# A change to a kernel

A Trainium2 kernel in raw Bass for eight cores. Each change is traced through the code before it is run; then its result is given, and at the end why.

## The inputs

From the reference program:

~~~python
kernel_name = 'mk_recurrent_d1_jaxref_2048_70be0d'
~~~

The reference program's inputs, by name, type and shape, before any split over the cores:

~~~text
L0_attn_x: float32 [4, 4096, 2048]
L0_attn_wq_down: float32 [1536, 2048]
L0_attn_wq_up: float32 [2048, 1536]
L0_attn_wq_rope: float32 [1024, 1536]
L0_attn_q_norm_w: float32 [1536]
L0_attn_wkv_down: float32 [512, 2048]
L0_attn_kv_norm_w: float32 [512]
L0_attn_wkv_up: float32 [4096, 512]
L0_attn_wk_rope: float32 [64, 2048]
L0_attn_wo: float32 [2048, 2048]
L0_ffn_gate_w: float32 [5632, 2048]
L0_ffn_up_w: float32 [5632, 2048]
L0_ffn_down_w: float32 [2048, 5632]
L0_ffn_gate_s: float32 [5632]
L0_ffn_up_s: float32 [5632]
L0_ffn_down_s: float32 [2048]
~~~

## The kernel

This version passes the check below. Parts that the changes do not touch are left out, as marked.

~~~python
import math
import numpy as np
import ml_dtypes
from contextlib import ExitStack
import concourse.bass as bass
import concourse.mybir as mybir
from concourse.bass_utils import run_bass_kernel_spmd
F32 = mybir.dt.float32
BF16 = mybir.dt.bfloat16
AF = mybir.ActivationFunctionType
ALU = mybir.AluOpType
AX = mybir.AxisListType
BF = ml_dtypes.bfloat16
B_, S, D = 4, 4096, 2048
NH, DN, DR, DV = 16, 128, 64, 128
QR, KVR, INTER = 1536, 512, 5632
NDC = D // 128
NRQ = QR // 128
NRKV = KVR // 128
NIC = INTER // 128
SCALE = 1.0 / math.sqrt(DN + DR)
EPS_LN, EPS_RMS = 1e-5, 1e-6
NEG = -1.0e30
THETA = 10000.0
OWN = S // 2
NB = OWN // 128
VS = 132
def _own_rows(par):
    return np.concatenate([np.arange(128) + (2 * i + par) * 128 for i in range(NB)])
def _angles(positions):
    invf = THETA ** (-np.arange(0, DR, 2, dtype=np.float64) / DR)
    ang = np.asarray(positions, dtype=np.float64)[None, :] * invf[:, None]
    return np.cos(ang).astype(np.float32), np.sin(ang).astype(np.float32)
def _tiles(mat, rows, cols):
    r, c = mat.shape
    return np.ascontiguousarray(
        mat.reshape(r // rows, rows, c // cols, cols).transpose(2, 1, 0, 3)
        .reshape(c // cols * rows, r // rows * cols))
def _prep(inputs):
    a = lambda x: np.ascontiguousarray(np.asarray(x, dtype=np.float32))
    w = {}
    w["wqd"] = _tiles(a(inputs["L0_attn_wq_down"]).T, 128, 256)
    w["wkvd"] = _tiles(a(inputs["L0_attn_wkv_down"]).T, 128, KVR)
    ev, od = list(range(0, DR, 2)), list(range(1, DR, 2))
    w["wkr"] = _tiles(a(inputs["L0_attn_wk_rope"])[ev + od + od + ev].T, 128, 128)
    wqr = a(inputs["L0_attn_wq_rope"])
    perm = [h * DR + d for hg in range(4) for z in (ev, od) for h in range(4 * hg, 4 * hg + 4) for d in z]
    w["wqr"] = _tiles(wqr[perm].T, 128, 256)
    kvu = a(inputs["L0_attn_wkv_up"]).reshape(NH, DN + DV, KVR)
# ... lines 50 to 67 left out
    for c in range(8):
# ... lines 69 to 73 left out
        cos, sin = _angles(rows)
        m["csk"] = np.ascontiguousarray(np.concatenate([cos, cos, -sin, sin], axis=0))
        m["csq"] = np.ascontiguousarray(np.concatenate([np.tile(cos[:, :OWN], (4, 1)),
                                                        np.tile(sin[:, :OWN], (4, 1))], axis=0))
        q, k = np.arange(128)[:, None], np.arange(128)[None, :]
        tri = np.where(k <= q, 0.0, NEG)
        far = np.full((128, 128), 0.0 if par == 1 else NEG)
        m["mask"] = np.concatenate([tri, far], axis=1).astype(BF)
        maps.append(m)
        metas.append(own)
    return maps, metas
class KB:
    SEMS = (["ph", "p", "v", "a", "g", "qc", "wa0", "wa1", "wa2", "xb0", "xb1", "xb2", "xst0", "xst1", "cs0", "cs1",
             "kst", "qst0", "qst1", "qst2", "qst3", "wr0", "wr1", "wr2", "wr3", "csq",
             "kv0", "kv1", "kv2", "kv3", "kv4", "kv5", "kv6", "kv7", "wu0", "wu1", "qp0", "qp1",
             "dc0", "dc1", "dc2", "dc3"]
            + [f"t{i}" for i in range(7)] + [f"{k}{z}{q}" for k in ("ot", "ost") for z in range(2) for q in range(4)] + [f"xt{z}{t}" for z in range(4) for t in range(2)] + [f"wq{z}" for z in range(6)]
            + ["cc", "cx0", "cx1", "cy0", "cy1", "cot", "gw0", "gw1", "dw0", "dw1", "dw2", "wo", "x0", "x1", "x2", "out0", "out1", "out2"])
    SELF = -1
    COMPUTE = ("ph", "p", "v", "a", "g")
    LATE = ("dc0", "dc1", "dc2", "dc3", "gw0", "gw1", "cx0", "cx1", "cy0", "cy1", "wr0", "wr1", "wr2", "wr3")
    def __init__(self):
        self.dry = True
        self.n = {s: 0 for s in self.SEMS}
        self.ms = {}
        self.sh = {}
        self.lastwait = {}
    def inc(self, instr, sem, k=1):
        self.n[sem] += k
        if not self.dry:
            instr.then_inc(self.sh[sem], k)
    def mark(self, key, sem):
        if self.dry:
            self.ms[key] = self.n[sem]
    def due(self, eng, sem, val):
        if val is None or val <= 0:
            return None
        k = (id(eng), sem)
        if self.lastwait.get(k, -1) >= val:
            return None
        self.lastwait[k] = val
        return val
    def wait(self, eng, sem, key):
        if self.dry:
            return
        val = self.n[sem] if key == self.SELF else self.ms.get(key)
        val = self.due(eng, sem, val)
        if val is not None:
            eng.wait_ge(self.sh[sem], val)
    def go(self, eng, make, waits, sem, key=None, k=1):
        if self.dry:
            self.n[sem] += k
            if key is not None:
                self.ms[key] = self.n[sem]
            return
        left = []
        for ws, wk in waits:
            val = self.n[ws] if wk == self.SELF else self.ms.get(wk)
            val = self.due(eng, ws, val)
            if val is not None:
                left.append((ws, val))
        for ws, val in left[:-1]:
            eng.wait_ge(self.sh[ws], val)
        instr = make()
        if left:
            instr._wait_ge(self.sh[left[-1][0]], left[-1][1])
        self.inc(instr, sem, k)
class _DryInstr:
    def then_inc(self, *a, **k):
        return self
class DryEng:
    def __getattr__(self, name):
        return lambda *a, **k: _DryInstr()
def r3(ap2d, nchunks):
    return ap2d.rearrange("p (a f) -> p a f", a=nchunks)
LAG = 6
NX = 3
NP, NPT, NS = 5, 7, 3
BORDER = [15, 0, 14, 1, 13, 2, 12, 3, 11, 4, 10, 5, 9, 6, 8, 7]
def build():
    nc = bass.Bass("TRN2", target_bir_lowering=False)
    dt = lambda name, shape, dtype, kind: nc.dram_tensor(name, shape, dtype, kind=kind).ap()
# ... lines 156 to 160 left out
    wqd_d = dt("wqd", [6 * 128, NDC * 256], F32, ein)
# ... lines 162 to 182 left out
    kb = KB()
    SELF = KB.SELF
    with ExitStack() as gctx:
        sbt = lambda n, sh, d: gctx.enter_context(nc.sbuf_tensor(n, sh, d))
# ... lines 187 to 189 left out
        for s in KB.SEMS:
            kb.sh[s] = gctx.enter_context(nc.semaphore("sem_" + s))
# ... lines 192 to 196 left out
        def run_phase(sections):
            came = dict(kb.n)
            def wrap(name, fn):
                def g(e):
                    if not kb.dry and phase_idx[0]:
                        if name == "tensor":
                            for s_ in ("v", "a"):
                                e.wait_ge(kb.sh[s_], came[s_])
                        else:
                            e.wait_ge(kb.sh["ph"], 5 * phase_idx[0])
                    pre = dict(kb.n)
                    fn(e)
                    for s_ in KB.SEMS:
                        if s_ not in KB.COMPUTE and s_ not in KB.LATE and kb.n[s_] != pre[s_]:
                            kb.wait(e, s_, SELF)
                    if own_sem[name]:
                        kb.wait(e, own_sem[name], SELF)
                    kb.inc(e.nop(), "ph")
                return g
            wsecs = [(n_, wrap(n_, f_)) for n_, f_ in sections]
            snap = dict(kb.n)
# ... lines 218 to 227 left out
        sbr = lambda n, sh, d: rctx.enter_context(nc.sbuf_tensor(n, sh, d))
        qraw = sbr("qraw", [128, NRQ * OWN], BF16)
        kro = sbr("kro", [128, S], BF16)
        mix = sbr("mix", [128, 12 * 1024], BF16)
        with ExitStack() as ctx:
            sb = lambda n, sh, d: ctx.enter_context(nc.sbuf_tensor(n, sh, d))
            ps = lambda n, sh, d: ctx.enter_context(nc.psum_tensor(n, sh, d))
            ones = sb("ones", [128, 128], F32)
            wqd = sb("wqd_s", [128, NDC * QR], BF16)
            wkvd = sb("wkvd_s", [128, NDC * KVR], BF16)
            wkr = sb("wkr_s", [128, NDC * 128], BF16)
            qnw = sb("qnw_s", [128, NRQ], F32)
            kvnw = sb("kvnw_s", [128, NRKV], F32)
            xb = [mix[:, i * 4096:(i + 1) * 4096].bitcast(F32) for i in range(NX)]
            xn = [sb(f"xn{i}", [128, D], BF16) for i in range(2)]
            xt = [sb(f"xt{i}", [128, NDC * 256], BF16) for i in range(4)]
            st6 = [sb(f"st6_{i}", [128, 24], F32) for i in range(NX)]
            mv = [sb(f"mv{i}", [128, 2], F32) for i in range(NX)]
            ln = [sb(f"ln{i}", [128, 6], F32) for i in range(NX)]
            sq = [sb(f"sq{i}", [128, 512], F32) for i in range(2)]
            acck = [sb(f"acck{i}", [128, 512], F32) for i in range(2)]
            accq = sb("accq", [128, 512], F32)
            cs = sb("cs", [128, 256], F32)
            nu = sb("nu", [128, 256], F32)
            nr = sb("nr", [128, 256], F32)
            nt = sb("nt", [128, 256], F32)
            rt = sb("rt", [64, 256], F32)
            kvst = sb("kvst", [128, NRKV * 256], BF16)
            sqc = [sb(f"sqc{i}", [128, 2], F32) for i in range(4)]
            ps_kv = [ps(f"ps_kv{i}", [128, 512], F32) for i in range(4)]
            ps_mm = [ps(f"ps_mm{i}", [128, 512], F32) for i in range(3)]
            ps_st = ps("ps_st", [128, 512], F32)
            CSEQ = [8, 9, 0, 10, 1, 11, 2, 12, 3, 13, 4, 14, 5, 15, 6, 7]
            NC = len(CSEQ)
            wqr = [mix[:, i * 3072:(i + 1) * 3072] for i in range(4)]
            LNS = 2 * NC
            def sched():
                ev = []
                for n in range(3):
                    for t in range(2):
                        ev += [("L1", n, t), ("L2", n, t)]
                pend = {}
                for n, c in enumerate(CSEQ):
                    jobs = ([("q", 0), ("q", 1), ("q", 2), ("kv", 0), ("kv", 1), ("kr", 0),
                             ("q", 3), ("q", 4), ("q", 5)] if c < 8 else [("kv", 0), ("kv", 1), ("kr", 0)])
                    todo = []
                    if n + 3 < NC:
                        for t in range(2):
                            todo += [[("L1", n + 3, t)], [("L2", n + 3, t)]]
                    after, pend = pend, {}
                    if c < 8:
                        after.setdefault(7, []).extend([("kb", n), ("kn", n)])
                        after.setdefault(8, []).append(("ka", n))
                        pend = {1: [("qc", n)], 2: [("qd", n)]}
                    else:
                        pend = {1: [("kb", n), ("kn", n)], 2: [("ka", n)]}
                    for j, job in enumerate(jobs):
                        ev.append(("job", n, job))
                        for _ in range(2 if c >= 8 else 1):
                            if todo:
                                ev += todo.pop(0)
                        ev += after.get(j, [])
                    for left in todo:
                        ev += left
                return ev + pend.get(1, []) + pend.get(2, [])
            EV = sched()
            bank_of, gcount = {}, 0
            for ev_ in EV:
                if ev_[0] == "job" and ev_[2][0] != "kv":
                    bank_of[(ev_[1],) + ev_[2]] = gcount
                    gcount += 1
            order_mm = {g: k for k, g in bank_of.items()}
            stat_done, last_stat = {}, []
            for ev_ in EV:
                if ev_[0] in ("kb", "qc"):
                    stat_done[ev_] = last_stat[-1] if last_stat else None
                    last_stat.append(("v", f"a_{ev_[0][0]}u_{ev_[1]}"))
            sq_prev, last_on, q_prev = {}, {}, {}
            for ev_ in EV:
                if ev_[0] == "job" and ev_[2][0] == "q":
                    n, r = ev_[1], ev_[2][1]
                    if r == 0:
                        q_prev[n] = last_on.get("n")
                        last_on["n"] = n
                    else:
                        sq_prev[(n, r)] = last_on.get(r % 2)
                        last_on[r % 2] = f"a_add_{n}_{r}"
            def bank(n, job):
                if job[0] == "kv":
                    return ps_kv[(n % 2) * 2 + job[1]]
                return ps_mm[bank_of[(n,) + job] % 3]
            def a_sync(e):
                def load(tt):
                    row = CSEQ[tt // 2] * 256 + (tt % 2) * 128
                    kb.inc(e.dma_start(out=xb[tt % NX], in_=xk_d[row:row + 128, :]), f"xb{tt % NX}", 16)
                    kb.mark(f"a_x_{tt}", f"xb{tt % NX}")
                def load_cs(n):
                    c = CSEQ[n]
                    kb.wait(e, "v", f"a_kro_{n - 1}")
                    kb.inc(e.dma_start(out=cs[:], in_=csk_d[:, c * 256:(c + 1) * 256]), "cs0", 16)
                    kb.mark(f"a_cs_{n}", "cs0")
                for tt in range(NX):
                    load(tt)
                for out_, in_ in ((i16, i16_d), (mask, mask_d), (qnw, qnw_d), (kvnw, kvnw_d)):
                    kb.inc(e.dma_start(out=out_[:], in_=in_), "qc", 16)
                kb.mark("a_consts", "qc")
                load_cs(0)
                for ev_ in EV:
                    if ev_[0] == "job" and ev_[2] == ("kv", 0) and ev_[1] > 0:
                        load_cs(ev_[1])
                    if ev_[0] != "L2":
                        continue
                    _, n, t = ev_
                    tt = n * 2 + t
                    kb.wait(e, "a", f"a_xn_{n}_{t}")
                    kb.wait(e, "p", f"a_jobs_{n - 4}")
                    kb.wait(e, f"xst{(n // 2) % 2}", f"a_xst_{n - 4}")
                    xt_ = f"xt{n % 4}{t}"
                    kb.inc(e.dma_start_transpose(
                        out=r3(xt[n % 4][:], NDC)[:, :, t * 128:(t + 1) * 128],
                        in_=xn[tt % 2][:]), xt_, 16)
                    kb.mark(f"a_xt_{n}_{t}", xt_)
                    if tt + NX < LNS:
                        load(tt + NX)
            def a_gp(e):
                H = NDC * KVR // 2
                for z in range(2):
                    kb.inc(e.dma_start(out=wkvd[:, z * H:(z + 1) * H], in_=wkvd_d[:, z * H:(z + 1) * H]),
                           "wa0", 16)
                kb.inc(e.dma_start(out=wkr[:], in_=wkr_d), "wa0", 16)
                kb.mark("a_wkv", "wa0")
                H = NDC * 256
                for z in range(6):
                    kb.wait(e, "a", f"a_xn_{(3 + z // 2) // 2}_{(3 + z // 2) % 2}")
                    kb.inc(e.dma_start(out=wqd[:, z * H:(z + 1) * H], in_=wqd_d[z * 128:(z + 1) * 128, :]),
                           f"wq{z}", 16)
                    kb.mark(f"a_wq_{z}", f"wq{z}")
                for ev_ in EV:
                    if ev_[0] == "job":
                        _, n, job = ev_
                        if job == ("kv", 1):
                            kb.go(e, lambda: e.tensor_tensor(acck[1][:], acck[1][:], acck[0][:], ALU.add),
                                  [("a", f"a_sq_{n}_kv_1"), ("g", SELF)], "g")
                            kb.go(e, lambda: e.tensor_tensor(acck[1][:, 0:256], acck[1][:, 0:256],
                                                             acck[1][:, 256:512], ALU.add),
                                  [("g", SELF)], "g", f"a_kadd_{n}")
                        if job[0] != "q" or job[1] == 0:
                            continue
                        r = job[1]
                        kb.go(e, lambda: e.tensor_tensor(accq[:], accq[:], sq[r % 2][:], ALU.add),
                              [("a", f"a_sq_{n}_q_{r}"), ("g", SELF)], "g", f"a_add_{n}_{r}")
                        if r == 2:
                            for t in range(2):
                                kb.wait(e, f"xt{n % 4}{t}", f"a_xt_{n}_{t}")
                            c = CSEQ[n]
                            dst = r3(xnscr[(c // 2) * 128:(c // 2 + 1) * 128, :], NDC)
                            s_ = f"xst{(n // 2) % 2}"
                            kb.wait(e, s_, f"a_xst_{n - 4}")
                            kb.inc(e.dma_start(out=dst[:, :, (c % 2) * 256:(c % 2 + 1) * 256],
                                               in_=r3(xt[n % 4][:], NDC)), s_, 16)
                            kb.mark(f"a_xst_{n}", s_)
                    elif ev_[0] == "ka":
                        n = ev_[1]
                        c = CSEQ[n]
                        kb.wait(e, "v", f"a_ka_{n}")
                        dst = r3(kvscr[(c // 2) * 128:(c // 2 + 1) * 128, :], NRKV)
                        kb.inc(e.dma_start(out=dst[:, :, (c % 2) * 256:(c % 2 + 1) * 256],
                                           in_=r3(kvst[:], NRKV)), "kst", 16)
                        kb.mark(f"a_kst_{n}", "kst")
                    if ev_ == ("L2", NC - 1, 1):
                        kb.wait(e, "a", f"a_xn_{NC - 1}_1")
                        for hg in range(4):
                            kb.inc(e.dma_start(out=wqr[hg], in_=wqr_d[hg * 128:(hg + 1) * 128, :]), f"wr{hg}", 16)
                            kb.mark(f"r_w_{hg}", f"wr{hg}")
            def a_tensor(e):
                kb.wait(e, "wa0", "a_wkv")
                kb.wait(e, "v", "a_ones")
                kb.wait(e, "qc", "a_consts")
                seen_chunk = -1
                for ev_ in EV:
                    if ev_[0] == "job":
# ... lines 409 to 413 left out
                        if job[0] == "q":
                            kb.wait(e, f"wq{job[1]}", f"a_wq_{job[1]}")
                        if job[0] == "kv":
                            kb.wait(e, "v", f"a_ka_{n - 2}")
                        else:
                            pk = order_mm.get(bank_of[(n,) + job] - 3)
                            if pk:
                                kb.wait(e, "v", f"a_ev_{pk}")
                        bk = bank(n, job)
                        X = xt[n % 4]
                        for z in range(1 if job[0] == "kr" else 2):
                            for dc in range(NDC):
                                if job[0] == "kv":
                                    k0 = dc * KVR + (job[1] * 2 + z) * 128
                                    wt = wkvd[:, k0:k0 + 128]
                                elif job[0] == "kr":
                                    wt = wkr[:, dc * 128:(dc + 1) * 128]
                                else:
                                    k0 = job[1] * NDC * 256 + dc * 256 + z * 128
                                    wt = wqd[:, k0:k0 + 128]
                                mm_ = e.matmul(bk[:, z * 256:(z + 1) * 256], wt, X[:, dc * 256:(dc + 1) * 256],
                                               start=(dc == 0), stop=(dc == NDC - 1))
                        kb.inc(mm_, "p")
                        kb.mark(f"a_mm_{n}_{job}", "p")
                        kb.mark(f"a_jobs_{n}", "p")
                    elif ev_[0] in ("kb", "qc"):
                        n = ev_[1]
                        if stat_done[ev_]:
                            kb.wait(e, *stat_done[ev_])
                        if ev_[0] == "kb":
                            kb.wait(e, "g", f"a_kadd_{n}")
                            mm_ = e.matmul(ps_st[:, 0:256], ones[:], acck[1][:, 0:256], start=True, stop=True)
                        else:
                            kb.wait(e, "g", f"a_add_{n}_5")
                            for tt in range(2):
                                for z in range(2):
                                    k0 = z * 256 + tt * 128
                                    mm_ = e.matmul(ps_st[:, tt:tt + 1], accq[:, k0:k0 + 128], ones[:, 0:1],
                                                   start=(z == 0), stop=(z == 1))
                        kb.inc(mm_, "p")
                        kb.mark(f"a_{ev_[0]}_{n}", "p")
            def newton(e, n, tag, cols, out_ap, mul):
                u, w, r0, t2 = (c_[:] for c_ in cols)
                kb.go(e, lambda: e.tensor_tensor(t2, r0, r0, ALU.mult), [("a", f"a_r0_{tag}_{n}"), ("v", SELF)], "v")
                kb.go(e, lambda: e.tensor_tensor(t2, t2, u, ALU.mult), [("v", SELF)], "v")
                kb.go(e, lambda: e.tensor_scalar(t2, t2, -0.5 * mul, 1.5 * mul, ALU.mult, ALU.add), [("v", SELF)], "v")
                kb.go(e, lambda: e.tensor_tensor(out_ap, r0, t2, ALU.mult), [("v", SELF)], "v", f"a_rs_{tag}_{n}")
            def a_vec(e):
                kb.go(e, lambda: e.memset(ones[:], 1.0), [], "v", "a_ones")
                kb.go(e, lambda: e.memset(kro[64:128, :], 0.0), [], "v")
                for ev_ in EV:
                    if ev_[0] == "L1":
                        _, n, t = ev_
                        tt = n * 2 + t
# ... lines 468 to 473 left out
                        kb.go(e, lambda: e.tensor_scalar(ln[sl][:, 0:1], mv[sl][:, 1:2], EPS_LN, None,
                                                         ALU.add, ALU.bypass), [("v", SELF)], "v")
                        kb.go(e, lambda: e.reciprocal(ln[sl][:, 1:2], ln[sl][:, 0:1]),
                              [("v", SELF)], "v", f"a_w1_{n}_{t}")
                    elif ev_[0] == "L2":
                        _, n, t = ev_
                        sl = (n * 2 + t) % NX
                        c_ = lambda i: ln[sl][:, i:i + 1]
                        kb.go(e, lambda: e.scalar_tensor_tensor(c_(3), c_(2), c_(2), c_(0), ALU.mult, ALU.mult),
                              [("a", f"a_r0_{n}_{t}")], "v")
                        kb.go(e, lambda: e.tensor_scalar(c_(3), c_(3), -0.5, 1.5, ALU.mult, ALU.add),
                              [("v", SELF)], "v")
                        kb.go(e, lambda: e.tensor_tensor(c_(4), c_(2), c_(3), ALU.mult), [("v", SELF)], "v")
# ... lines 487 to 489 left out
                    elif ev_[0] == "job":
                        _, n, job = ev_
                        c = CSEQ[n]
                        bk = bank(n, job)
                        if job[0] == "q":
                            kb.wait(e, "qc", "a_consts")
                            r = job[1]
                            dst = r3(qraw[:], NRQ)[:, 2 * r:2 * r + 2, c * 256:(c + 1) * 256]
                            wt = qnw[:, 2 * r:2 * r + 2].unsqueeze(2).broadcast_to([128, 2, 256])
                            kb.go(e, lambda: e.tensor_tensor(dst, r3(bk[:], 2), wt, ALU.mult),
                                  [("a", f"a_sq_{n}_q_{r}")], "v", f"a_ev_{(n,) + job}")
                        elif job[0] == "kr":
                            kb.go(e, lambda: e.tensor_tensor(nt[0:64, :], bk[0:64, 0:256], cs[0:64, :], ALU.mult),
                                  [("p", f"a_mm_{n}_{job}"), ("cs0", f"a_cs_{n}"), ("v", SELF)], "v")
                            kb.go(e, lambda: e.tensor_tensor(rt[:], bk[64:128, 0:256], cs[64:128, :], ALU.mult),
                                  [], "v", f"a_ev_{(n,) + job}")
                            kb.go(e, lambda: e.tensor_tensor(kro[0:64, c * 256:(c + 1) * 256], nt[0:64, :],
                                                             rt[:], ALU.add),
                                  [("v", SELF)], "v", f"a_kro_{n}")
                    elif ev_[0] in ("kb", "qc"):
                        n = ev_[1]
                        u, w, dim, N = ((nu, nr, KVR, 256) if ev_[0] == "kb" else (sqc[0], sqc[1], QR, 2))
                        kb.go(e, lambda: e.tensor_scalar(u[:], ps_st[:, 0:N], 1.0 / dim, EPS_RMS,
                                                         ALU.mult, ALU.add),
                              [("p", f"a_{ev_[0]}_{n}")], "v", f"a_{ev_[0][0]}u_{n}")
                        kb.go(e, lambda: e.reciprocal(w[:], u[:]), [("v", SELF)], "v",
                              f"a_w1_{ev_[0]}_{n}")
                    elif ev_[0] == "qd":
                        n = ev_[1]
                        c = CSEQ[n]
                        newton(e, n, "qc", sqc, scq[:, c * 2:(c + 1) * 2], SCALE)
                    elif ev_[0] == "kn":
                        n = ev_[1]
                        newton(e, n, "kb", (nu, nr, nr, nt), nu[:], 1.0)
                    elif ev_[0] == "ka":
                        n = ev_[1]
                        kb.wait(e, "qc", "a_consts")
                        kb.wait(e, "v", SELF)
                        kb.wait(e, "kst", f"a_kst_{n - 1}")
                        for rc in range(NRKV):
                            src = ps_kv[(n % 2) * 2 + rc // 2][:, (rc % 2) * 256:(rc % 2 + 1) * 256]
                            kb.go(e, lambda: e.scalar_tensor_tensor(
                                kvst[:, rc * 256:(rc + 1) * 256], src, kvnw[:, rc:rc + 1], nu[:],
                                ALU.mult, ALU.mult), [("p", f"a_mm_{n}_{('kv', rc // 2)}")], "v", f"a_ka_{n}")
            def a_scalar(e):
                for ev_ in EV:
                    if ev_[0] == "L1":
                        _, n, t = ev_
                        sl = (n * 2 + t) % NX
                        kb.go(e, lambda: e.activation(ln[sl][:, 2:3], ln[sl][:, 1:2], AF.Sqrt),
                              [("v", f"a_w1_{n}_{t}")], "a", f"a_r0_{n}_{t}")
                    elif ev_[0] == "L2":
                        _, n, t = ev_
                        tt = n * 2 + t
# ... lines 544 to 546 left out
                        kb.go(e, lambda: e.activation(xn[tt % 2][:], xb[tt % NX], AF.Identity,
                                                      bias=ln[tt % NX][:, 5:6], scale=ln[tt % NX][:, 4:5]),
                              [("v", f"a_ln_{n}_{t}")], "a", f"a_xn_{n}_{t}")
                    elif ev_[0] == "job":
                        _, n, job = ev_
                        if job[0] == "kr":
                            continue
                        nm, r = job
                        bk = bank(n, job)
                        if nm == "kv":
                            dst = acck[r]
                            w_ = [("p", f"a_kb_{n - 1}")]
                        elif r == 0:
                            dst = accq
                            w_ = [("p", f"a_qc_{q_prev[n]}")]
                        else:
                            dst = sq[r % 2]
                            w_ = [("g", sq_prev[(n, r)])]
                        kb.go(e, lambda: e.activation(dst[:], bk[:], AF.Square),
                              w_ + [("p", f"a_mm_{n}_{job}")], "a", f"a_sq_{n}_{nm}_{r}")
                    elif ev_[0] in ("kb", "qc"):
                        n = ev_[1]
                        w, r0 = (nr, nr) if ev_[0] == "kb" else (sqc[1], sqc[2])
                        kb.go(e, lambda: e.activation(r0[:], w[:], AF.Sqrt),
                              [("v", f"a_w1_{ev_[0]}_{n}")], "a", f"a_r0_{ev_[0]}_{n}")
            run_phase([("sync", a_sync), ("gpsimd", a_gp), ("tensor", a_tensor),
                       ("vector", a_vec), ("scalar", a_scalar)])
        kvcn = sbr("kvcn", [128, NRKV * S], BF16)
        wups = sbr("wups", [128, 2 * 20 * 128], BF16)
        wup = [wups[:, i * 2560:(i + 1) * 2560] for i in range(2)]
        xc = [qraw[:, i * NDC * 512:(i + 1) * NDC * 512] for i in range(2)]
        oc = qraw[:, 2 * NDC * 512:3 * NDC * 512]
        gw = [kvcn[:, i * 2 * D:i * 2 * D + D] for i in range(2)]
        uw = [kvcn[:, i * 2 * D + D:(i + 1) * 2 * D] for i in range(2)]
        wo = kvcn[:, 4 * D:4 * D + NH * 512]
        def load_wup(e, h, part=None):
            cols = slice(0, 2560) if part is None else slice(part * 256, (part + 1) * 256)
            kb.inc(e.dma_start(out=wup[h % 2][:, cols], in_=wup_d[h * 128:(h + 1) * 128, cols]), f"wu{h % 2}", 16)
            kb.mark(f"b_wu_{h}", f"wu{h % 2}")
        with ExitStack() as ctx:
            sb = lambda n, sh, d: ctx.enter_context(nc.sbuf_tensor(n, sh, d))
            ps = lambda n, sh, d: ctx.enter_context(nc.psum_tensor(n, sh, d))
            cq = sb("cq", [128, OWN], F32)
            sn = sb("sn", [128, OWN], F32)
            rp = [[sb(f"rp{i}_{j}", [128, 512], F32) for j in range(4)] for i in range(2)]
            qst = [[sb(f"qst{i}_{z}", [128, 512], BF16) for z in range(2)] for i in range(2)]
            ps_r = [ps(f"ps_r{i}", [128, 512], F32) for i in range(6)]
            def r_sync(e):
                kb.inc(e.dma_start(out=cq[:], in_=csq_d[0:128, :]), "csq", 16)
                kb.inc(e.dma_start(out=sn[:], in_=csq_d[128:256, :]), "csq", 16)
                kb.mark("r_cs", "csq")
                for c in range(8):
                    kb.inc(e.dma_start(out=r3(kvcn[:], NRKV)[:, :, c * 512:(c + 1) * 512],
                                       in_=r3(kvscr[c * 128:(c + 1) * 128, :], NRKV)), f"kv{c}", 16)
                    kb.mark(f"r_kv_{c}", f"kv{c}")
            def r_gp(e):
                for h in range(2):
                    load_wup(e, h)
                for hg in range(4):
                    for c in range(4):
                        u = hg * 4 + c
                        kb.wait(e, f"qst{(u % 2) * 2}", f"r_st_{u - 2}_0")
                        kb.wait(e, f"qst{(u % 2) * 2 + 1}", f"r_st_{u - 2}_1")
                        R = rp[u % 2]
                        kb.go(e, lambda: e.tensor_tensor(qst[u % 2][0][:], R[0][:], R[1][:], ALU.subtract),
                              [("g", SELF), ("v", f"r_t_{u}")], "g", f"r_o_{u}_0")
                        kb.go(e, lambda: e.tensor_tensor(qst[u % 2][1][:], R[2][:], R[3][:], ALU.add),
                              [("g", SELF)], "g", f"r_o_{u}_1")
            def r_tensor(e):
                for hg in range(4):
# ... lines 617 to 628 left out
            def r_vec(e):
                kb.wait(e, "csq", "r_cs")
                for hg in range(4):
                    for c in range(4):
                        u = hg * 4 + c
                        R = rp[u % 2]
                        cc, ss = cq[:, c * 512:(c + 1) * 512], sn[:, c * 512:(c + 1) * 512]
                        E, O = ps_r[(u % 3) * 2], ps_r[(u % 3) * 2 + 1]
                        kb.wait(e, "g", f"r_o_{u - 2}_1")
                        kb.go(e, lambda: e.tensor_tensor(R[0][:], E[:], cc, ALU.mult), [("p", f"r_mm_{u}_0")], "v")
                        kb.go(e, lambda: e.tensor_tensor(R[3][:], E[:], ss, ALU.mult), [], "v")
                        kb.go(e, lambda: e.tensor_tensor(R[1][:], O[:], ss, ALU.mult), [("p", f"r_mm_{u}_1")], "v")
                        kb.go(e, lambda: e.tensor_tensor(R[2][:], O[:], cc, ALU.mult), [], "v", f"r_t_{u}")
            def r_scalar(e):
                for hg in range(4):
                    for c in range(4):
                        u = hg * 4 + c
                        for z in range(2):
                            s_ = f"qst{(u % 2) * 2 + z}"
                            kb.wait(e, "g", f"r_o_{u}_{z}")
                            kb.inc(e.dma_start(
                                out=qpscr[(hg * 2 + z) * 128:(hg * 2 + z + 1) * 128, c * 512:(c + 1) * 512],
                                in_=qst[u % 2][z][:]), s_, 16)
                            kb.mark(f"r_st_{u}_{z}", s_)
            run_phase([("sync", r_sync), ("gpsimd", r_gp), ("tensor", r_tensor),
                       ("vector", r_vec), ("scalar", r_scalar)])
        with ExitStack() as ctx:
            sb = lambda n, sh, d: ctx.enter_context(nc.sbuf_tensor(n, sh, d))
            ps = lambda n, sh, d: ctx.enter_context(nc.psum_tensor(n, sh, d))
# ... lines 658 to 673 left out
            UNITS = []
# ... lines 675 to 679 left out
            NU = len(UNITS)
            PER_H = NU // NH
            PIECES = []
# ... lines 683 to 685 left out
            NPC = len(PIECES)
            AT = {}
            for k in range(NPC):
                AT.setdefault(1 + k * (PER_H - 3) // NPC, []).append(k)
            LASTU = {h: (h + 1) * PER_H - 1 for h in range(NH)}
            LASTROW = {}
            for n, (h, i, s_, ns, row) in enumerate(UNITS):
                LASTROW[h, row - h * NB] = n
            QUARTERS = {3: (7, 4), 0: (7, 7), 2: (15, 4), 1: (15, 7)}
            def width(i, s_, ns):
                return 512 if s_ < ns - 1 else 128 * (i % 4 + 1)
            def steps():
                ev = [("piece", 0, k) for k in range(NPC)]
                for n in range(NU + LAG + 1):
                    if n >= LAG + 1:
                        ev.append(("merge", n - LAG - 1))
                    if n < NU:
                        ev.append(("S", n))
                    if n >= LAG and n - LAG < NU:
                        ev.append(("PV", n - LAG))
                    if n < NU and UNITS[n][0] + 1 < NH:
                        ev += [("piece", UNITS[n][0] + 1, k) for k in AT.get(n % PER_H, [])]
                return ev
            EV = steps()
# ... lines 710 to 714 left out
            def buf(ev_):
                return ps_s[ring[ev_] % NS]
            def emptied(ev_):
                k = ring[ev_] - NS
                return freed[k] if k >= 0 else None
            def load_gu(e, i, u, part=None):
                cols = slice(0, D) if part is None else slice(part * 512, (part + 1) * 512)
                for dst, src in ((gw[u % 2], gate_d), (uw[u % 2], up_d)):
                    kb.inc(e.dma_start(out=dst[:, cols], in_=src[i * 128:(i + 1) * 128, cols]), f"gw{u % 2}", 16)
                kb.mark(f"c_guw_{u}", f"gw{u % 2}")
            def load_xc(e, g2, z, part, parts):
                w_ = NDC * 512 // parts
                sem = f"c{'xy'[part * 2 // parts]}{z}"
                row, cols = (g2 * 2 + z) * 128, slice(part * w_, (part + 1) * w_)
                kb.inc(e.dma_start(out=xc[z][:, cols], in_=xnscr[row:row + 128, cols]), sem, 16)
                kb.mark(f"c_x_{g2}_{z}_{part * 2 // parts}", sem)
            LASTP = f"b_pc_{NH - 1}_{NPC - 1}"
# ... lines 732 to 760 left out
                def load_qp(h):
                    for z in range(2):
                        row = ((h // 4) * 2 + z) * 128 + 32 * (h % 4)
                        kb.inc(e.dma_start(out=qp[h % 2][z * 32:(z + 1) * 32, :],
                                           in_=qpscr[row:row + 32, :]), f"qp{h % 2}", 16)
                    kb.mark(f"b_qp_{h}", f"qp{h % 2}")
                load_qp(0)
                load_qp(1)
                def store_o(h, quarters):
                    for q in quarters:
                        kb.wait(e, f"ot{h % 2}{q}", f"b_ot_{h}_{q}")
                        kb.inc(e.dma_start(out=oscr[q * 128:(q + 1) * 128, h * 512:(h + 1) * 512],
                                           in_=ot[h % 2][:, q * 512:(q + 1) * 512]), f"ost{h % 2}{q}", 16)
                        kb.mark(f"b_ost_{h}_{q}", f"ost{h % 2}{q}")
# ... lines 775 to 798 left out
            def b_tensor(e):
                for c in range(8):
                    kb.wait(e, f"kv{c}", f"r_kv_{c}")
                for ev_ in EV:
                    if ev_[0] == "piece":
# ... lines 804 to 807 left out
                        W = wup[h % 2]
# ... lines 809 to 830 left out
                    elif ev_[0] == "S":
# ... lines 832 to 839 left out
                        P = r3(buf(ev_)[:], 2)
# ... lines 841 to 855 left out
                    elif ev_[0] == "PV":
# ... lines 857 to 862 left out
                        V = r3(vv[h % 2][:], 32)
# ... lines 864 to 869 left out
            def b_vec(e):
                kb.go(e, lambda: e.tensor_scalar(nscq[:], scq[:], -1.0, None, ALU.mult, ALU.bypass), [], "v")
                for ev_ in EV:
                    if ev_[0] == "S":
# ... lines 874 to 877 left out
                        last = bia[(n - 1) % 8][:] if s_ > 0 else None
                        kb.wait(e, "v", f"b_bia_{n - 1}" if n else SELF)
                        kb.wait(e, "p", f"b_s_{n}")
                        kb.go(e, lambda: e.tensor_scalar(r3(junk[:, 0:2 * w], 2), r3(buf(ev_)[:], 2)[:, :, 0:w],
# ... lines 882 to 884 left out
                    elif ev_[0] == "merge":
                        n = ev_[1]
                        h, i, s_, ns, row = UNITS[n]
                        A = oacc[row % 4]
                        O = ps_o[n % 2]
# ... lines 890 to 900 left out
            def b_scalar(e):
                for ev_ in EV:
# ... lines 903 to 917 left out
                    elif ev_[0] == "piece":
                        _, h, k = ev_
                        kind, c = PIECES[k]
                        if h >= 2:
                            kb.wait(e, "p", f"b_pv_{LASTU[h - 2]}" if kind == "v" else f"b_s_{LASTU[h - 2]}")
                        if kind == "q":
                            dst, src = qn[h % 2][:, c * 512:(c + 1) * 512], buf(ev_)[:, 0:512]
# ... lines 925 to 932 left out
        with ExitStack() as ctx:
            sb = lambda n, sh, d: ctx.enter_context(nc.sbuf_tensor(n, sh, d))
            ps = lambda n, sh, d: ctx.enter_context(nc.psum_tensor(n, sh, d))
# ... lines 936 to 944 left out
            NGU = NIC * 2
            def hdn(i, lo, hi):
                return hdn_a[:, i * 1024 + lo:i * 1024 + hi] if i < 32 else mix[:, (i - 32) * 1024 + lo:(i - 32) * 1024 + hi]
            def c_sync(e):
# ... lines 949 to 952 left out
                for g in range(4):
                    for db in range(4):
                        kb.wait(e, f"dc{db}", f"c_cast_{db}")
                        for pc in range(11):
# ... lines 957 to 962 left out
                            if pc in (2, 4, 6, 8):
                                part = pc // 2 - 1
                                cols = slice(part * 2048, (part + 1) * 2048)
                                kb.wait(e, "p", f"c_wo_{g}_{db - 1}" if db else f"c_wo_{g - 1}_3")
                                kb.inc(e.dma_start(out=wo[:, cols], in_=wo16[db * 128:(db + 1) * 128, cols]), "wo", 16)
                                kb.mark(f"c_wol_{g}_{db}", "wo")
# ... lines 969 to 975 left out
                def load_x(k):
                    row, db = (k // 16) * 512 + (k % 4) * 128, (k // 4) % 4
                    kb.wait(e, f"out{k % 3}", f"c_out_{k - 3}")
                    kb.inc(e.dma_start(out=xo[k % 3], in_=xk_d[row:row + 128, db * 512:(db + 1) * 512]),
                           f"x{k % 3}", 16)
                    kb.mark(f"c_xl_{k}", f"x{k % 3}")
                def next_gu(i, u):
                    kb.wait(e, "p", f"c_gui_{u - 2}")
                    load_gu(e, i, u)
                def cast(u):
                    db, pc = u // 11, u % 11
                    kb.inc(e.dma_start(out=d16[db * 128:(db + 1) * 128, pc * 2048:(pc + 1) * 2048],
                                       in_=down_d[db * 128:(db + 1) * 128, pc * 2048:(pc + 1) * 2048]),
                           f"dc{db}", 16)
                    if pc in (3, 7):
                        z = pc // 7
                        kb.inc(e.dma_start(out=wo16[db * 128:(db + 1) * 128, z * 4096:(z + 1) * 4096],
                                           in_=wo_d[db * 128:(db + 1) * 128, z * 4096:(z + 1) * 4096]),
                               f"dc{db}", 16)
                    kb.mark(f"c_cast_{db}", f"dc{db}")
# ... lines 996 to 1017 left out
            def c_tensor(e):
                q = 0
                for g2 in range(2):
# ... lines 1021 to 1047 left out
                    for hf in range(2):
                        g = g2 * 2 + hf
                        for db in range(4):
                            k0 = (g * 4 + db) * 4
                            if db or hf:
                                kb.wait(e, "v", f"c_y_{k0 - 1}")
                            for ic in range(NIC):
                                if ic % 4 == 0:
# ... lines 1056 to 1071 left out
                            if db or hf:
                                kb.wait(e, "v", f"c_r_{k0 - 1}")
                            for tt in range(4):
                                for hh in range(NH):
# ... lines 1076 to 1128 left out
_BUILD_CACHE = {}
def kernel(**inputs):
    maps, metas = _prep(inputs)
    if "nc" not in _BUILD_CACHE:
        _BUILD_CACHE["nc"] = build()
    nc = _BUILD_CACHE["nc"]
    res = run_bass_kernel_spmd(nc, maps, core_ids=list(range(8)))
    y = np.empty((B_, S, D), dtype=np.float32)
    for c in range(8):
        y[c // 2][metas[c]] = res.results[c]["out"]
    return y
~~~

## The check

Each version is built for the chip and then run in the instruction-level simulator with its race detector on. The run must end, and the outputs must be finite and agree with the reference within bounds. A version can fail by a data race, a semaphore race, a deadlock, NaN or inf, wrong values, a read of memory that it has not written, or a refusal by the build. The simulator fills memory that was never written with NaN and refuses most reads of bytes that still belong to an earlier tile.

## Change 1, to the kernel above

~~~diff
--- before.py
+++ after.py
@@ -83,7 +83,7 @@
         metas.append(own)
     return maps, metas
 class KB:
-    SEMS = (["ph", "p", "v", "a", "g", "qc", "wa0", "wa1", "wa2", "xb0", "xb1", "xb2", "xst0", "xst1", "cs0", "cs1",
+    SEMS = (["ph", "p", "v", "a", "g", "qc", "wa0", "wa1", "wa2", "xb0", "xb1", "xb2", "xst0", "xst1", "xst2", "xst3", "cs0", "cs1",
              "kst", "qst0", "qst1", "qst2", "qst3", "wr0", "wr1", "wr2", "wr3", "csq",
              "kv0", "kv1", "kv2", "kv3", "kv4", "kv5", "kv6", "kv7", "wu0", "wu1", "qp0", "qp1",
              "dc0", "dc1", "dc2", "dc3"]
@@ -247,6 +247,9 @@
             sq = [sb(f"sq{i}", [128, 512], F32) for i in range(2)]
             acck = [sb(f"acck{i}", [128, 512], F32) for i in range(2)]
             accq = sb("accq", [128, 512], F32)
+            late = [qraw[:, r * OWN + 1536:(r + 1) * OWN].bitcast(F32) for r in range(4)]
+            def acq(n, z):
+                return late[2 * n - 2 + z] if n in (1, 2) else accq[:, z * 256:(z + 1) * 256]
             cs = sb("cs", [128, 256], F32)
             nu = sb("nu", [128, 256], F32)
             nr = sb("nr", [128, 256], F32)
@@ -257,17 +260,36 @@
             ps_kv = [ps(f"ps_kv{i}", [128, 512], F32) for i in range(4)]
             ps_mm = [ps(f"ps_mm{i}", [128, 512], F32) for i in range(3)]
             ps_st = ps("ps_st", [128, 512], F32)
-            CSEQ = [8, 9, 0, 10, 1, 11, 2, 12, 3, 13, 4, 14, 5, 15, 6, 7]
+            CSEQ = [0, 1, 2, 8, 9, 3, 10, 4, 11, 5, 12, 6, 13, 14, 7, 15]
+            FIRST = 3
             NC = len(CSEQ)
             wqr = [mix[:, i * 3072:(i + 1) * 3072] for i in range(4)]
             LNS = 2 * NC
             def sched():
                 ev = []
-                for n in range(3):
-                    for t in range(2):
-                        ev += [("L1", n, t), ("L2", n, t)]
-                pend = {}
+                norm = lambda n, t: [("L1", n, t), ("L2", n, t)]
+                for n in range(2):
+                    ev += norm(n, 0) + norm(n, 1)
+                add = lambda n, *js: [("job", n, j) for j in js]
+                kv = [("kv", 0), ("kv", 1), ("kr", 0)]
+                ev += add(0, *kv) + norm(2, 0) + norm(2, 1) + add(1, ("kv", 0)) + [("kb", 0), ("kn", 0)] + add(1, ("kv", 1)) + [("ka", 0)]
+                ev += add(1, ("kr", 0))
+                for r in range(2):
+                    ev += add(0, ("q", r)) + ([("kb", 1), ("kn", 1)] if r == 0 else []) + add(1, ("q", r))
+                    if r == 0:
+                        ev += [("ka", 1)]
+                ev += add(2, *kv) + add(2, ("q", 0)) + [("kb", 2), ("kn", 2)] + add(2, ("q", 1)) + [("ka", 2)]
+                for r in range(2, 6):
+                    for n in range(3):
+                        ev += add(n, ("q", r))
+                        if r in (2, 4) and n:
+                            ev += norm(3 + (r == 4), n - 1)
+                        if r == 5 and n:
+                            ev += [("qc", 0) if n == 1 else ("qd", 0)] + norm(5, n - 1)
+                pend = {0: [("qc", 1)], 1: [("qd", 1), ("qc", 2)], 2: [("qd", 2)]}
                 for n, c in enumerate(CSEQ):
+                    if n < FIRST:
+                        continue
                     jobs = ([("q", 0), ("q", 1), ("q", 2), ("kv", 0), ("kv", 1), ("kr", 0),
                              ("q", 3), ("q", 4), ("q", 5)] if c < 8 else [("kv", 0), ("kv", 1), ("kr", 0)])
                     todo = []
@@ -302,16 +324,18 @@
                 if ev_[0] in ("kb", "qc"):
                     stat_done[ev_] = last_stat[-1] if last_stat else None
                     last_stat.append(("v", f"a_{ev_[0][0]}u_{ev_[1]}"))
-            sq_prev, last_on, q_prev = {}, {}, {}
+            sq_prev, last_on, q_prev, sqi = {}, {}, {}, {}
             for ev_ in EV:
                 if ev_[0] == "job" and ev_[2][0] == "q":
                     n, r = ev_[1], ev_[2][1]
                     if r == 0:
-                        q_prev[n] = last_on.get("n")
-                        last_on["n"] = n
+                        which = n if n in (1, 2) else 0
+                        q_prev[n] = last_on.get(("n", which))
+                        last_on["n", which] = n
                     else:
-                        sq_prev[(n, r)] = last_on.get(r % 2)
-                        last_on[r % 2] = f"a_add_{n}_{r}"
+                        sqi[(n, r)] = len(sqi) % 2
+                        sq_prev[(n, r)] = last_on.get(sqi[(n, r)])
+                        last_on[sqi[(n, r)]] = f"a_add_{n}_{r}"
             def bank(n, job):
                 if job[0] == "kv":
                     return ps_kv[(n % 2) * 2 + job[1]]
@@ -341,7 +365,7 @@
                     tt = n * 2 + t
                     kb.wait(e, "a", f"a_xn_{n}_{t}")
                     kb.wait(e, "p", f"a_jobs_{n - 4}")
-                    kb.wait(e, f"xst{(n // 2) % 2}", f"a_xst_{n - 4}")
+                    kb.wait(e, f"xst{n % 4}", f"a_xst_{n - 4}")
                     xt_ = f"xt{n % 4}{t}"
                     kb.inc(e.dma_start_transpose(
                         out=r3(xt[n % 4][:], NDC)[:, :, t * 128:(t + 1) * 128],
@@ -357,12 +381,13 @@
                 kb.inc(e.dma_start(out=wkr[:], in_=wkr_d), "wa0", 16)
                 kb.mark("a_wkv", "wa0")
                 H = NDC * 256
-                for z in range(6):
-                    kb.wait(e, "a", f"a_xn_{(3 + z // 2) // 2}_{(3 + z // 2) % 2}")
-                    kb.inc(e.dma_start(out=wqd[:, z * H:(z + 1) * H], in_=wqd_d[z * 128:(z + 1) * 128, :]),
-                           f"wq{z}", 16)
-                    kb.mark(f"a_wq_{z}", f"wq{z}")
                 for ev_ in EV:
+                    if ev_ in (("L2", 1, 1), ("L2", 2, 1)):
+                        kb.wait(e, "a", f"a_xn_{ev_[1]}_1")
+                        for z in range(2) if ev_[1] == 1 else range(2, 6):
+                            kb.inc(e.dma_start(out=wqd[:, z * H:(z + 1) * H], in_=wqd_d[z * 128:(z + 1) * 128, :]),
+                                   f"wq{z}", 16)
+                            kb.mark(f"a_wq_{z}", f"wq{z}")
                     if ev_[0] == "job":
                         _, n, job = ev_
                         if job == ("kv", 1):
@@ -374,14 +399,16 @@
                         if job[0] != "q" or job[1] == 0:
                             continue
                         r = job[1]
-                        kb.go(e, lambda: e.tensor_tensor(accq[:], accq[:], sq[r % 2][:], ALU.add),
-                              [("a", f"a_sq_{n}_q_{r}"), ("g", SELF)], "g", f"a_add_{n}_{r}")
+                        for z in range(2):
+                            kb.go(e, lambda: e.tensor_tensor(acq(n, z), acq(n, z),
+                                                             sq[sqi[(n, r)]][:, z * 256:(z + 1) * 256], ALU.add),
+                                  [("a", f"a_sq_{n}_q_{r}"), ("g", SELF)], "g", f"a_add_{n}_{r}")
                         if r == 2:
                             for t in range(2):
                                 kb.wait(e, f"xt{n % 4}{t}", f"a_xt_{n}_{t}")
                             c = CSEQ[n]
                             dst = r3(xnscr[(c // 2) * 128:(c // 2 + 1) * 128, :], NDC)
-                            s_ = f"xst{(n // 2) % 2}"
+                            s_ = f"xst{n % 4}"
                             kb.wait(e, s_, f"a_xst_{n - 4}")
                             kb.inc(e.dma_start(out=dst[:, :, (c % 2) * 256:(c % 2 + 1) * 256],
                                                in_=r3(xt[n % 4][:], NDC)), s_, 16)
@@ -447,8 +474,7 @@
                             kb.wait(e, "g", f"a_add_{n}_5")
                             for tt in range(2):
                                 for z in range(2):
-                                    k0 = z * 256 + tt * 128
-                                    mm_ = e.matmul(ps_st[:, tt:tt + 1], accq[:, k0:k0 + 128], ones[:, 0:1],
+                                    mm_ = e.matmul(ps_st[:, tt:tt + 1], acq(n, z)[:, tt * 128:(tt + 1) * 128], ones[:, 0:1],
                                                    start=(z == 0), stop=(z == 1))
                         kb.inc(mm_, "p")
                         kb.mark(f"a_{ev_[0]}_{n}", "p")
@@ -511,7 +537,7 @@
                         u, w, dim, N = ((nu, nr, KVR, 256) if ev_[0] == "kb" else (sqc[0], sqc[1], QR, 2))
                         kb.go(e, lambda: e.tensor_scalar(u[:], ps_st[:, 0:N], 1.0 / dim, EPS_RMS,
                                                          ALU.mult, ALU.add),
-                              [("p", f"a_{ev_[0]}_{n}")], "v", f"a_{ev_[0][0]}u_{n}")
+                              [("p", f"a_{ev_[0]}_{n}"), ("v", SELF)], "v", f"a_{ev_[0][0]}u_{n}")
                         kb.go(e, lambda: e.reciprocal(w[:], u[:]), [("v", SELF)], "v",
                               f"a_w1_{ev_[0]}_{n}")
                     elif ev_[0] == "qd":
@@ -557,10 +583,12 @@
                             dst = acck[r]
                             w_ = [("p", f"a_kb_{n - 1}")]
                         elif r == 0:
-                            dst = accq
-                            w_ = [("p", f"a_qc_{q_prev[n]}")]
+                            for z in range(2):
+                                kb.go(e, lambda: e.activation(acq(n, z), bk[:, z * 256:(z + 1) * 256], AF.Square),
+                                      [("p", f"a_qc_{q_prev[n]}"), ("p", f"a_mm_{n}_{job}")], "a", f"a_sq_{n}_{nm}_{r}")
+                            continue
                         else:
-                            dst = sq[r % 2]
+                            dst = sq[sqi[(n, r)]]
                             w_ = [("g", sq_prev[(n, r)])]
                         kb.go(e, lambda: e.activation(dst[:], bk[:], AF.Square),
                               w_ + [("p", f"a_mm_{n}_{job}")], "a", f"a_sq_{n}_{nm}_{r}")
~~~

### Trace

1. The diff, in order.
 - SEMS gains `xst2`, `xst3`.
 - `late`: four float32 views over qraw, chunk r of 0..3, columns 1536..2047 in bf16, so 256 float32 each. `acq(n, z)` picks a view for n = 1, 2 and a half of accq otherwise.
 - CSEQ is reordered, FIRST = 3, and sched gets a new opening for n = 0..2.
 - `q_prev` is keyed by accumulator; `sqi` alternates the sq buffers in job order.
 - xst waits and stores use `n % 4`.
 - wqd loads move into the a_gp event loop.
 - GpSimd adds and the r = 0 squares are split by z; the qc matmuls read `acq(n, z)`.
 - The `u` write gains a ("v", SELF) wait.

2. CSEQ and positions: 0:0, 1:1, 2:2, 3:8, 4:9, 5:3, 6:10, 7:4, 8:11, 9:5, 10:12, 11:6, 12:13, 13:14, 14:7, 15:15. All sixteen chunks appear once. Chunks below 8 fall at n = 0, 1, 2, 5, 7, 9, 11, 14.

3. Does every norm appear once, in order? The opening has 0, 1, then 2, then 3 (r = 2), 4 (r = 4), 5 (r = 5). The loop from n = 3 adds n + 3 = 6 onward to 15. Complete and in order.

4. Do the late views collide with qraw data? Columns 1536..2047 of chunks 0..3 hold q chunks c = 6, 7 for r = 0, 1. Chunk 6 is at n = 11, chunk 7 at n = 14. The last readers of the views are the qc matmuls for n = 1, 2, placed in pend at n = 3: pend 0 gives qc 1, pend 1 gives qd 1 and qc 2. VectorE writes them at n = 11 after `a_sq_11_q_0`, which follows `a_mm_11`; TensorE issues that after qc 2, and p counts complete in order, since matmuls complete in program order. Covered. Offset 1536 × 2 bytes is 4-byte aligned, and r × 4096 bytes also.

5. The tail of pend: for n = 3 (c = 8), `after` is the old pend with keys 0, 1, 2, and jobs j run 0, 1, 2. All are emitted. The new pend for n = 3 is {1: kb/kn, 2: ka}, emitted in n = 4. For c < 8 after a c ≥ 8 chunk, keys 1 and 2 of `after` hold kb/ka and 7, 8 are added. The final n = 15 is c = 15, so `return ev + pend.get(1) + pend.get(2)` emits kb, kn, ka. Its predecessor n = 14 (c = 7) leaves qc, qd at 1, 2. Complete.

6. ps_kv banks: n = 2 reuses n = 0's. TensorE waits `a_ka_0`. ka 0 precedes job (2, kv) in EV. For n = 3, `a_ka_1` sits after (1, q, 0); fine. n = 4 needs ka 2, emitted in the opening.

7. acck: ScalarE's kv squares wait `a_kb_{n-1}`. In EV, job (1, kv, 0) comes before kb 0. Does a cycle arise? TensorE emits (1, kv, 0), then kb 0, which waits `a_kadd_0`. GpSimd's kadd 0 is at (0, kv, 1), needing only n = 0 squares. ScalarE at (1, kv, 0) blocks until p reaches kb 0, and nothing before that on TensorE needs ScalarE beyond the transposes of xn 0 and 1, already earlier. The norm 2 events precede it. No cycle. (1, kv, 1) follows kb 0. For (2, kv), kb 1 was emitted earlier. For n = 3, kb 2 is earlier.

8. ScalarE at kb 0: `a_r0_kb_0` needs VectorE's reciprocal. VectorE reaches it after (1, kv, 0), which VectorE ignores, and kr 0. That needs cs 0. Fine.

9. load_cs: a_sync calls it at job (n, kv 0), n > 0, waiting `a_kro_{n-1}`. In EV, (1, kv, 0) is after norm 2. The L2 of 2 needs `a_jobs_{-2}`, none. For n = 2, job (2, kv, 0) waits kro 1, kr 1 being earlier. Sync then proceeds to norms 3, 4, 5. L2 of n = 4 waits `a_jobs_0`, marked at the last job of n = 0, that is (0, q, 5).

10. Is that met? norm(4) is emitted at r = 4, n = 1, 2, before (0, q, 5). Sync's transpose of n = 4 waits for job (0, q, 5), which does not depend on it. ScalarE's xn 4 writes: the xn buffer tt % 2 reuse needs the transpose of tt - 2. xn(4, 0), tt = 8, needs xt(3, 0), without a jobs wait since a_jobs_{-1} is absent. xn(4, 1), tt = 9, needs xt(3, 1). So norms 4 pass. Then norm 5 at r = 5: L2 (5, 0), tt = 10, needs xt(4, 0), which waits for p at `a_jobs_0` = (0, q, 5). In EV norm(5, 0) follows (1, q, 5). ScalarE's earlier events include the square of (0, q, 5); TensorE gets (0, q, 5) with banks evacuated. Order consistent.

11. xst: transpose of n = 4 waits `a_xst_0` on `xst0`, the store issued by GpSimd at (0, q, 2), earlier. Transpose of n = 5 into xt[1] waits `a_jobs_1` = (1, q, 5), and qc is not an xt reader. xn(5, 1), tt = 11, needs xt(4, 1) only. L1 (6, 0), tt = 12, comes after job (3, kv 0); L2 needs xt(5, 0), waiting (1, q, 5). L2 (6, 1) needs xt(5, 1), same. L1 (7, 0) in n = 4: xn needs xt(6, 0), waiting `a_jobs_2` = (2, q, 5), emitted. Sound. The x loads for tt + 3 are issued by sync after each transpose; L1 tt = 10 needs the load issued at tt = 7, n = 3. L1 tt = 11 needs the load after tt = 8's transpose, waiting (0, q, 5), before norm(5, 1). L1 tt = 12 needs tt = 9. No cycle.

12. Semaphores xst: one in-flight store per slot, with a wait on `a_xst_{n-4}` first. For a chunk n - 4 with c ≥ 8 the mark is absent, so could the previous user of slot n % 4 be further back? Store n's: 0 (xst0), 1, 2, 5 (xst1, waits 1), 7 (xst3), 9 (xst1, waits 5), 11 (xst3, waits 7), 14 (xst2; n - 4 = 10 absent; previous user is 2). GpSimd then issues the n = 14 store with no wait on store 2 itself, but the n = 6 transpose waited `a_xst_2` on sync, and by a chain through xt, jobs and squares GpSimd's accumulate for (14, q, 2) follows. Ordered transitively. In the old two-semaphore form a shared count could be mixed; the new one is cleaner.

13. wqd and `mix`: wqd is its own tensor, so the moved wait is only pacing. TensorE waits `wq{r}`. At (L2, 2, 1) GpSimd issues z = 2..5, after its (0, kv, 1) work. `a_xn_2_1` does not depend on wq. GpSimd's kadd for n = 0 is before norm 2; fine. wqr goes to `mix`, which is xb, after xn(15, 1): xb reuse is covered by that last read, since ScalarE is strict FIFO.

14. sq buffers: alternate on sqi, with `sq_prev` waiting the add that last read that buffer; mark `a_add` is overwritten by z = 1, so it covers both halves. accq: for n = 5, q_prev is 0, so it waits `a_qc_0`; for n = 1, 2 none prior. GpSimd's r = 1 add needs the r = 0 square: ScalarE order plus the wait `a_sq_n_q_1` covers it because the count is cumulative. The add for z = 1 has its ("a") wait deduplicated, harmless.

15. Mark keys in go: the second z overwrites. The VectorE eviction waits `a_sq_{n}_q_{r}`, thus both halves; PSUM bank shared only after both reads. Good.

16. Shared `sqc`: now qc 1, qd 1, qc 2, qd 2 and qc 0, qd 0 may interleave. pend gives key 0 qc 1; key 1 [qd 1, qc 2]; key 2 qd 2. qc 2's `u` write follows qd 1 on VectorE, with SELF wait. ScalarE's r0 for qc 2 waits its w1, after qd 1's reads. For `nu`: kb 1 writes `nu` after ka 0, whose reads are in kvst writes; SELF covers it. kb 1 comes after (0, q, 0); ka 0 is before. kb 2 comes after ka 1. In the later stream, kb n follows ka n-1.

17. ps_st: TensorE waits `stat_done` of the previous stat. Key: `a_{ev_[0][0]}u_{n}`, "k" or "q". EV order is used, so it holds. qc writes columns 0..1 with start per column, each group closed before the next; z = 0, 1 sequential.

18. kvst: `ka` waits `a_kst_{n-1}`; GpSimd issues kst at ka. dst rows c // 2, consistent with phase r loads. GpSimd blocking at ka 0 on VectorE: VectorE ka 0 needs (0, kv) and newton; GpSimd has nothing pending they need beyond kadd 0 and, before ka 0, kadd 1 at (1, kv, 1), whose squares wait kb 0. No cycle. At ka 1 GpSimd has done (1, q, 0), skipped; fine.

19. ps_mm rotation: `order_mm` is built in EV order, and VectorE evicts in the same order. VectorE at kb 1, after (0, q, 0), needs TensorE kb 1, which needs kadd 1, already earlier. At ka 2 similar.

20. The L1/L2 wait lines for xn, st6 and xb reuse are partly left out; the shown norms remain in tt order. TensorE's xt wait (lines 409 to 413) is left out, named with `seen_chunk`.21. Weighing. No fault was found. The riskiest new access is the float32 `late` view laid over qraw: ScalarE writes the first square there, GpSimd adds, TensorE reads in qc 1 and qc 2, and VectorE later puts chunk 6 (n = 11) and chunk 7 (n = 14) on the same bytes. It closes through `[("a", f"a_sq_{n}_q_{r}")]` behind `("p", f"a_mm_{n}_{job}")`, issued after both qc matmuls. The bf16 evictions before that, chunks 0 to 5, end at column 1535. The residual doubt lies in the left-out waits on xt, st6 and xn. The forecast is a pass.

Verdict before the run: it passes the check (chance of passing: 84 in 100).

### Result

The version passed the check. It also gave the right result on a Trainium2 chip.

## Why change 1 passed

A near version failed with a data race:

~~~text
RaceCondition: Single-core race (core 0)
WRITE(nu) without proper synchronization with prior op READ(nu) which is DVE instruction #610, but this WRITE is only synchronized with DVE instructions through #606.
Prior Instruction I-4150 : DVE TensorScalarPtr out=[dt.bfloat16@kvst_set+768:[[1024, 128], [1, 256]]] in=[dt.float32@ps_kv1_set+256:[[512, 128], [1, 256]], dt.float32@kvnw_s_set+3:[[4, 128], [1, 1]], dt.float32@nu_set:[[256, 128], [1, 256]]] op0=AluOpType.mult reverse0=False op1=AluOpType.mult reverse1=False apply_transpose=False is_tensor_scalar_addr=False is_scalar_tensor_tensor=True is_tensor_tensor_scan=False negate_second_output=False  update:S[sem_v]++1
[cut]
~~~

From that version to this one:

~~~diff
--- before.py
+++ after.py
@@ -538,5 +538,5 @@
                         kb.go(e, lambda: e.tensor_scalar(u[:], ps_st[:, 0:N], 1.0 / dim, EPS_RMS,
                                                          ALU.mult, ALU.add),
-                              [("p", f"a_{ev_[0]}_{n}")], "v", f"a_{ev_[0][0]}u_{n}")
+                              [("p", f"a_{ev_[0]}_{n}"), ("v", SELF)], "v", f"a_{ev_[0][0]}u_{n}")
                         kb.go(e, lambda: e.reciprocal(w[:], u[:]), [("v", SELF)], "v",
                               f"a_w1_{ev_[0]}_{n}")
~~~

The tightest place is `nu` between `ka` and the next `kb`. All four `kvst` instructions of `ka` read `nu[:]` after one `kb.wait(e, "v", SELF)`, so that wait does not cover the last.

The new `CSEQ` places chunks 13 and 14 at n = 12 and 13. At n = 13, `n + 3 < NC` is false, so no norm events follow. VectorE then runs `ka` 12, the evictions of (14, q, 0) and (14, q, 1), which wait on ScalarE's count, and `kb` 13, which overwrites `nu`. Without the added `("v", SELF)` nothing there waits for those reads.

The near version's message fits: the read `kvst_set+768` from `ps_kv1_set+256` is #610, the fourth read of an even n, and the write is synchronised only through #606, just before the four. The pair `ka` 12 and `kb` 13 is likely; the message names no n. The one differing line adds that wait.

In the kernel before the change the similar chunks 8, 9 at the start had `L1` (5, 0), whose `tensor_scalar` waits on v, between `ka` 0 and `kb` 1.

The rule, that program order on VectorE does not order this write after the read, comes from the message. The Trainium skill page on VectorE measures stale read-after-write, not this write-after-read.

The trace in hindsight. Step 16 decided it: it names `nu`, the `kvst` reads and "SELF covers it". It is right but checks `kb` 1, where the `kr` job of n = 1 already waits on v after `ka` 0. The place that needs the new wait is `ka` 12 to `kb` 13, covered there only by the general line "kb n follows ka n-1". Step 21 called the `late` views riskiest instead. Step 20 rests on left-out lines; the pass on simulator and chip settles its doubt about xt, st6 and xn for this version. That the near version would go wrong on the chip is not run.

To carry over. When a schedule is reordered, list for each scratch tile that VectorE both reads and rewrites the instructions from its last read up to its next write, and check that a wait there (on VectorE's own count, for instance) or an explicit drain covers that read, especially near the end where filler work runs out.
